# A change to a kernel

A Trainium2 kernel in raw Bass. Each change is traced through the code before it is run; then its result is given, and at the end why.

## The inputs

From the reference program:

~~~python
kernel_name = 'mk_decoder_postln_d2_seqx_r4_847a3f'
~~~

The reference program's inputs, by name, type and shape:

~~~text
x: float32 [16, 128, 512]
ctx_512: float32 [16, 128, 128]
L0_attn_wq: float32 [512, 512]
L0_attn_bq: float32 [512]
L0_attn_wk: float32 [128, 512]
L0_attn_bk: float32 [128]
L0_attn_wv: float32 [128, 512]
L0_attn_bv: float32 [128]
L0_attn_wo: float32 [512, 512]
L0_attn_bo: float32 [512]
L0_xattn_Wq: float32 [2048, 512]
L0_xattn_w_kc_q: float32 [16, 128, 384]
L0_xattn_w_kc_kv: float32 [16, 128, 128]
L0_xattn_W_qr: float32 [16, 384, 64]
L0_xattn_W_kr: float32 [16, 128, 64]
L0_xattn_Wo: float32 [512, 2048]
L0_ffn_w1: float32 [1408, 512]
L0_ffn_w2: float32 [1408, 512]
L0_ffn_w3: float32 [512, 1408]
L1_attn_Wqkv: float32 [512, 1536]
L1_attn_bqkv: float32 [1536]
L1_attn_Wout: float32 [512, 512]
L1_attn_bout: float32 [512]
L1_attn_slopes: float32 [16]
L1_xattn_Wq: float32 [512, 512]
L1_xattn_Wkv_expand: float32 [1024, 128]
L1_xattn_Wout: float32 [512, 512]
L1_ffn_gate_weight: float32 [8, 512]
L1_ffn_gate_up_weights: float32 [8, 704, 512]
L1_ffn_down_weights: float32 [8, 512, 352]
L1_ffn_shared_gate_up: float32 [1408, 512]
L1_ffn_shared_down: float32 [512, 704]
~~~

## The kernel

This version passes the check below. Parts that the changes do not touch are left out, as marked.

~~~python
import concourse.bass as bass
from concourse import mybir
from contextlib import ExitStack
F32 = mybir.dt.float32
F32R = mybir.dt.float32r
U32 = mybir.dt.uint32
ALU = mybir.AluOpType
ACT = mybir.ActivationFunctionType
AX = mybir.AxisListType.X
P = 128
B = 16
DM = 512
C = DM // P
GT = 4
G = B // GT
N = GT * P
H = 16
D = DM // H
KV = 4
XH = 16
XR = 64
# ... lines 22 to 24 left out
E = 8
# ... lines 26 to 35 left out
class Stats:
    def __init__(self, sb, i):
        self.six, self.mv = sb(f"six{i}", [P, 6]), sb(f"mv{i}", [P, 2])
        self.ve, self.rs, self.spare = sb(f"ve{i}", [P, 1]), sb(f"rs{i}", [P, 1]), sb(f"spare{i}", [P, 2])
class Transposer:
    def __init__(self, S, xth, xtl, sem, bank_of):
        self.S, self.xth, self.xtl, self.bank_of = S, xth, xtl, bank_of
        self.full, self.hi, self.lo = sem("xt_full"), sem("xt_hi"), sem("xt_lo")
    def on_pe(self, pe, t):
        S = self.S
# ... lines 46 to 51 left out
    def on_dve(self, dve, t):
        dve.wait_ge(self.hi, t + 1)
        cols = slice(t * P, (t + 1) * P)
        dve.tensor_tensor(self.xtl[:, :, cols], four(self.S.bank[self.bank_of(t)]), f32(self.xth[:, :, cols]),
                          ALU.subtract).then_inc(self.lo, 1)
class Chain:
    def __init__(self, eng, sem):
        self.eng, self.sem, self.base, self.k = eng, sem, 0, 0
    def mark(self, ins):
        ins.then_inc(self.sem, 1)
        self.k += 1
        return self.base + self.k
    def link(self, ins):
        self.eng.wait_ge(self.sem, self.mark(ins))
    def wait(self, value):
        self.eng.wait_ge(self.sem, value)
    def turn(self, start, g, per):
        self.base, self.k = start + g * per, 0
def products(pe, out, wh, wl, xh, xl, first, last, **kw):
    pe.matmul(out, wh, xh, start=first, stop=False, **kw)
    pe.matmul(out, wh, xl, start=False, stop=False, **kw)
    return pe.matmul(out, wl, xh, start=False, stop=last, **kw)
class Ahead:
    def __init__(self, ctx, nc):
        words = DM + 3 * P + 3 * XR + P + DM
        sb = lambda n, shape, dt=F32: ctx.enter_context(nc.sbuf_tensor(f"ahead_{n}", shape, dt))
        self.krh, self.krl = sb("krh", [P, XH * XR], F32R), sb("krl", [P, XH * XR], F32R)
        self.kv = sb("kv", [P, B, P])
# ... lines 80 to 85 stand in the diff
        self.xgh, self.xgl = sb("xgh", [P, C, N], F32R), sb("xgl", [P, C, N], F32R)
        self.wqh, self.wql = sb("wqh", [P, C, DM], F32R), sb("wql", [P, C, DM], F32R)
        self.decay_kv = [sb(n, [P, C, DM], F32R) for n in ("wkh", "wkl", "wvh", "wvl")]
        first, second, third, fourth = self.decay_kv
        self.causal_kv = [first[:, i:i + 1, :] for i in range(C)]
        self.causal_o = (second, fourth)
        self.cgh, self.cgl = third[:, 0, :], third[:, 1, :]
        self.qt, self.kt = sb("qt", [P, 2, C, N]), sb("kt", [P, 2, C, N])
        self.v = sb("v", [P, 2, GT, H * D])
class Phase:
    def __init__(self, nc, name):
        self.nc, self.name, self.ctx, self.sems = nc, name, ExitStack(), []
    def __enter__(self):
        return self
    def sb(self, name, shape, dt=F32):
        return self.ctx.enter_context(self.nc.sbuf_tensor(f"{self.name}_{name}", shape, dt))
    def sem(self, name):
        self.sems.append(self.ctx.enter_context(self.nc.semaphore(f"{self.name}_{name}")))
        return self.sems[-1]
# ... lines 105 to 132 left out
def norm_stats(dve, ch, row, st, S):
    dve.tensor_copy(st.spare[:, 0:1], S.mhalf[:, :])
    ch.link(dve.bn_stats(out=st.six[:, :], in_=row))
    dve.tensor_copy(st.spare[:, 1:2], S.mhalf[:, :])
    ch.link(dve.bn_aggr(out=st.mv[:, :], in_=st.six[:, :]))
    return dve.tensor_scalar(st.ve[:, :], st.mv[:, 1:2], EPS, None, ALU.add)
def attention_phase(nc, S, kind, w):
    nk = 1 if kind == "gqa" else C
    kc = 1 if kind == "causal" else C
    vw = (KV if kind == "gqa" else H) * D
    soft = kind != "decay"
    bias = kind != "causal"
    scale = D ** -0.5
    NPP = 2 if soft else 4
    with Phase(nc, kind) as phase:
        sb, sem = phase.sb, phase.sem
        if kind == "gqa":
# ... lines 150 to 155 left out
        else:
            xgh, xgl, wqh, wql = S.pair.xgh, S.pair.xgl, S.pair.wqh, S.pair.wql
            qt, kt, v = S.pair.qt, S.pair.kt, S.pair.v
            wkh, wkl, wvh, wvl = S.pair.decay_kv if kind == "decay" else S.pair.causal_kv
        if kind == "causal":
            woh, wol = S.pair.causal_o
        else:
            woh, wol = sb("woh", [P, C, DM], F32R), sb("wol", [P, C, DM], F32R)
# ... lines 164 to 169 stand in the diff
            sums, rec = sb("sums", [P, 2, H]), sb("rec", [P, 2, H])
            spread = sb("spread", [P, DM])
            rts, on = sb("rts", [P, DM]), sb("on", [P, 2, DM])
            maskr, identr = sb("maskr", [P, P], F32R), sb("identr", [P, P], F32R)
        if kind == "causal":
            cs = sb("cs", [P, B, P])
        if kind != "gqa":
            cgh, cgl = S.pair.cgh, S.pair.cgl
            nkh, nkl, nvh, nvl = S.pair.causal_kv
        if bias:
            bqk = sb("bqk", [P, 8])
            bvr = sb("bvr", [P, 1 if kind == "gqa" else vw])
            bor = sb("bor", [P, DM])
        if kind == "gqa":
# ... lines 184 to 187 left out
        if kind == "decay":
# ... lines 189 to 203 left out
        x_in = [sem(f"x_in{g}") for g in range(G)]
# ... lines 205 to 208 left out
        pp_full, pp_hi, free_d, free_a = sem("pp_full"), sem("pp_hi"), sem("free_d"), sem("free_a")
# ... lines 210 to 212 left out
        ve_done, rs_done, dve_chain, act_chain = sem("ve_done"), sem("rs_done"), sem("dve_chain"), sem("act_chain")
# ... lines 214 to 278 left out
        dve_frees = {e: k + 1 for k, e in enumerate(by_dve)}
# ... lines 280 to 283 left out
        def wait_freed(eng, e):
            if e in act_frees:
                eng.wait_ge(free_a, act_frees[e])
            else:
                eng.wait_ge(free_d, dve_frees[e])
# ... lines 289 to 303 left out
        def _(sp):
# ... lines 305 to 309 left out
            for p, (src, hi, lo) in enumerate(pieces):
# ... lines 311 to 320 left out
                if kind == "gqa" and p >= 1:
                    sp.dma_start(S.X[:, p * GT:(p + 1) * GT, :], S.x_dram[:, p * GT:(p + 1) * GT, :]).then_inc(x_in[p], 16)
# ... lines 323 to 327 left out
            if kind == "gqa":
# ... lines 329 to 334 left out
            if kind == "decay":
                sp.wait_ge(zero_set, 1)
                with sp.Fori(0, SLOTS // P) as i:
                    for slots in (S.x_slots, S.y_slots):
                        rows = slots.rearrange("(i p) n -> i p n", p=P)[bass.ds(i, 1)].rearrange("o p n -> (o p) n")
                        sp.dma_start(rows, zeros[:, :]).then_inc(slots_zero, 16)
# ... lines 341 to 343 left out
                sp.wait_ge(pp_full, place[("v", G - 1, GT - 1)] + 1)
                sp.wait_ge(s_full, 2 * (B - GT))
                sp.dma_start(next_q, S.cross["q"].rearrange("p c n -> p (c n)")).then_inc(next_q_in, 16)
                for i, n in enumerate("kv"):
                    sp.dma_start(next_kv[:, i, :], S.cross[n].rearrange("p c n -> p (c n)")).then_inc(next_kv_in, 16)
        @block.gpsimd
# ... lines 350 to 355 stand in the diff
                pool.wait_ge(pp_full, place[("x", b, h)] + 1)
# ... lines 357 to 362 stand in the diff
                if what == "x" and bias and k > plan.index(("S", 0, 0)):
                    bias_row(b, h)
                elif what == "rec":
                    pool.wait_ge(rec_done, b + 1)
                    if b >= 1:
# ... lines 368 to 374 stand in the diff
        @block.scalar
        def _(act):
            ac = Chain(act, act_chain)
            if kind == "gqa":
# ... lines 379 to 382 left out
            def split(p):
                src, hi, lo = pieces[p]
                n = src.shape[1] * src.shape[2]
                if kind == "gqa" and p == 1:
# ... lines 387 to 391 left out
            def split_q():
                for c in range(C):
                    if kind == "gqa":
# ... lines 395 to 399 left out
            def constants():
                if soft:
# ... lines 402 to 404 left out
                    act.activation(maskr[:, :], (S.tril if kind == "gqa" else S.causal)[:, :], ACT.Copy).then_inc(const_hi, 1)
# ... lines 406 to 480 left out
        def _(dve):
            ch = Chain(dve, dve_chain)
            def split(p):
# ... lines 484 to 491 left out
                dve.tensor_tensor(flat(lo), whole, f32(flat(hi)), ALU.subtract).then_inc(ws_lo, 1)
            def constants():
                if kind == "decay":
                    dve.wait_ge(const_hi, 1)
                    upper16 = S.upper[:, :].unsqueeze(1).broadcast_to((P, H, P))
                    ch.link(dve.tensor_tensor(dec[:, :, :], dec[:, :, :], upper16, ALU.mult))
            def normalize(b):
                s = st[b % 2]
                row = S.X[:, b, :]
                dve.wait_ge(rs_done, b + 1)
                dve.tensor_scalar(row, row, s.mv[:, 0:1], s.rs[:, 0:1], ALU.subtract, ALU.mult).then_inc(x_normed, 1)
            def split_q():
                for c in range(C):
                    dve.wait_ge(wq_hi, c + 1)
                    if kind == "gqa":
# ... lines 507 to 510 left out
                    dve.tensor_tensor(wql[:, c, :], whole, f32(wqh[:, c, :]), ALU.subtract).then_inc(wq_lo, 1)
                if n_loads:
                    dve.wait_ge(const_in, 16 * n_loads)
            def biases():
                ch.link(dve.tensor_tensor(bt[:, :], bqk[:, :], brp[:, 0, :], ALU.mult))
                ch.link(dve.tensor_tensor(bsw[:, :], bsw[:, :], brp[:, 1, :], ALU.mult))
                ch.link(dve.tensor_tensor(bqk[:, :], bsw[:, :], bt[:, :], ALU.add))
# ... lines 518 to 523 stand in the diff
                        dve.tensor_tensor(wql[:, c, :], next_q[:, c * DM:(c + 1) * DM], f32(wqh[:, c, :]),
                                          ALU.subtract).then_inc(next_q_lo, 1)
                elif what == "nwkv":
                    for i, (hi, lo) in enumerate(((nkh, nkl), (nvh, nvl))):
                        dve.wait_ge(next_kv_hi, i + 1)
                        dve.tensor_tensor(lo[:, 0, :], next_kv[:, i, :], f32(hi[:, 0, :]), ALU.subtract).then_inc(next_kv_lo, 1)
                elif what == "wo":
                    dve.wait_ge(ws_hi, 1)
                    dve.tensor_tensor(flat(wol), ws[1], f32(flat(woh)), ALU.subtract).then_inc(ws_lo, 1)
                elif what in "qkv" and b == 0 and h == 0:
                    if what == "q":
                        split_q()
                        if kind == "gqa":
                            biases()
                    split("qkv".index(what) + 1)
                    if what == "v":
                        constants()
                if e in dve_frees:
                    if what == "out" and b:
                        normalize(b - 1)
                    dve.wait_ge(pp_full, place[e] + 1)
                bank = bank_of(e) if e in place else None
                if what == "nq":
                    dve.tensor_scalar(qt[:, 0, h, :], bank, scale, None, ALU.mult).then_inc(free_d, 1)
                elif what == "nk":
                    dve.tensor_copy(kt[:, 0, h, :], bank).then_inc(free_d, 1)
                elif what == "nv":
                    dve.tensor_copy(v[:, 0, h, :], bank).then_inc(free_d, 1)
                elif what in ("x", "c", "nx", "nc"):
# ... lines 553 to 555 left out
                    dve.tensor_tensor(lo, four(bank), f32(hi), ALU.subtract).then_inc(free_d, 1)
                elif what == "q":
# ... lines 558 to 564 left out
                    a.then_inc(free_d, 1)
                elif what == "k" and e in dve_frees:
# ... lines 567 to 571 left out
                    a.then_inc(free_d, 1)
                elif what == "v" and kind == "gqa" and h == 0:
                    dve.tensor_scalar(vt[:, :], bank, bvr[:, 0:1], None, ALU.add).then_inc(free_d, 1)
                elif what == "v" and kind == "gqa":
                    dve.tensor_copy(v[:, b % 2, :, :], four(bank)).then_inc(free_d, 1)
                elif what == "v":
# ... lines 578 to 582 left out
                    a.then_inc(free_d, 1)
# ... lines 584 to 586 left out
                elif what == "S":
                    dve.wait_ge(s_full, u + 1)
                    dve.tensor_tensor(pt[:, b % 2, 8 * h:8 * h + 8, :], unit_banks(h), dec[:, 8 * h:8 * h + 8, :],
                                      ALU.mult).then_inc(pt_done, 1)
                elif what == "kr":
                    dve.wait_ge(kr_hi, 1)
                    dve.tensor_tensor(S.ahead.krl[:, :], S.ahead.kr, f32(S.ahead.krh[:, :]), ALU.subtract).then_inc(kr_lo, 1)
                elif what == "T":
                    dve.wait_ge(pt_full, u + 1)
                    if kind == "gqa" and u == 2:
# ... lines 597 to 601 left out
                elif what == "pv" and soft:
                    dve.wait_ge(free_a, act_frees[("rt", b, 0)])
                    dve.tensor_tensor(on[:, b % 2, :], bank, rts[:, :], ALU.mult).then_inc(free_d, 1)
                elif what == "pv":
                    dve.wait_ge(pp_hi, hi_of[e])
                    dve.tensor_tensor(otl[:, b % 2, :], bank, f32(oth[:, b % 2, :]), ALU.subtract).then_inc(free_d, 1)
                elif what == "lo":
                    dve.wait_ge(oth_done, b + 1)
                    dve.tensor_tensor(otl[:, b % 2, :], on[:, b % 2, :], f32(oth[:, b % 2, :]),
                                      ALU.subtract).then_inc(otl_done, 1)
                elif what == "out":
                    row = S.X[:, b, :]
# ... lines 614 to 622 stand in the diff
                pe.wait_ge(turn_in, 16)
                for c in range(C):
# ... lines 625 to 635 left out
            if kind == "gqa":
                pe.wait_ge(S.ident_in, 16)
            for e in plan:
# ... lines 639 to 645 left out
                if what == "nx":
                    pe.wait_ge(x_normed, h + 1)
                    for c in range(C):
                        m = pe.transpose(bank[:, c * P:(c + 1) * P], S.X[:, h, c * P:(c + 1) * P], S.ident[:, :])
# ... lines 650 to 668 left out
                elif what == "x":
                    if kind == "gqa" and b == 0:
# ... lines 671 to 676 stand in the diff
                    if b == 1:
                        pe.wait_ge(x_in[0], 16)
                    for t in range(GT):
                        m = pe.transpose(bank[:, t * P:(t + 1) * P], cs[:, GT * b + t, :], S.ident[:, :])
                elif what in ("q", "k"):
                    if kind == "gqa" and e == ("q", 0, 0):
                        turn_weights()
                    if h == 0:
                        wait_freed(pe, ("c", b, 0) if what == "k" and kind == "causal" else ("x", b, GT - 1))
# ... lines 686 to 688 left out
                    src = [(cgh[:, :], cgl[:, :])] if what == "k" and kind == "causal" else \
                        [(xgh[:, c, :], xgl[:, c, :]) for c in range(C)]
                    for c, (xh, xl) in enumerate(src):
# ... lines 692 to 694 left out
                elif what == "v" and kind == "gqa":
# ... lines 696 to 711 left out
                elif what == "S":
# ... lines 713 to 723 left out
                    for j in range(4):
                        for x in range(2):
                            r = 2 * h + x
                            rows = slice(D * r, D * r + D)
# ... lines 728 to 746 left out
                elif what == "pv":
                    pe.wait_ge(pt_done, 2 * b + 2)
                    if not (kind == "causal" and b < GT):
                        wait_freed(pe, ("v", b // GT, 1 if kind == "gqa" else b % GT))
# ... lines 751 to 757 left out
                elif what == "out":
# ... lines 759 to 762 left out
                    if b == 0:
                        pe.wait_ge(ws_lo, 1 if kind == "causal" else 3)
# ... lines 765 to 771 left out
def latent_phase(nc, S, w):
    T = XH // 2
    GB = 2
    NG = B // GB
    NT = GB * P
    CB = DM + 3 * P + 3 * XR + P + DM
    with Phase(nc, "latent") as phase:
        sb, sem = phase.sb, phase.sem
        ahead2 = S.ahead.fold
        vl, vh = sb("vl", [P, XH, DM], F32R), sb("vh", [P, XH, DM], F32R)
        ch_, cl_ = sb("ch", [P, C, XH * XR], F32R), sb("cl", [P, C, XH * XR], F32R)
# ... lines 783 to 786 left out
        qt, kt = sb("qt", [P, 2, T, NT]), sb("kt", [P, 2, T, NT])
        pr, pt = sb("pr", [P, 8, P]), sb("pt", [P, 8, P])
        cth, ctl = sb("cth", [P, 2, N], F32R), sb("ctl", [P, 2, N], F32R)
# ... lines 790 to 795 stand in the diff
        last_use = [max((g for g in range(h) if staged[g] == staged[h]), default=None) for h in range(XH)]
        t1, t2 = pt[:, 0:4, :], pt[:, 4:8, :]
        turned = {("fv", 0, 0): [(0, 2)], ("q", 0, 0): [(2, 6)], ("q", 0, 1): [(6, 10), (10, 14)], ("fv", 9, 0): [(14, 16)]}
        turns = [rows for part in turned.values() for rows in part]
        kvr_in, kv_rot = sem("kvr_in"), sem("kv_rot")
        fold_in = S.fold_in + [sem(f"fold_in{i}") for i in range(2, 4)]
        pp_full, pp_hi, free_d, free_a = sem("pp_full"), sem("pp_hi"), sem("free_d"), sem("free_a")
        s_full, max_done, exp_done, p_norm = sem("s_full"), sem("max_done"), sem("exp_done"), sem("p_norm")
        pt_full, pt_done, out_done, y_free = sem("pt_full"), sem("pt_done"), sem("out_done"), sem("y_free")
        ct_full, ct_hi, ct_lo = sem("ct_full"), sem("ct_hi"), sem("ct_lo")
        ve_done, rs_done, dve_chain = sem("ve_done"), sem("rs_done"), sem("dve_chain")
# ... lines 807 to 810 left out
        units = [(0, 0), (1, 0), (0, 1), (1, 1)] + [(b, s) for b in range(GB, B) for s in range(2)]
        turn = {u: k for k, u in enumerate(units)}
        first = heads(0)[1:] + folds(0) + heads(0)[:1] + folds(1) + ks(0, 0, 1, 2, 3) + folds(2, 3) + qs(0, 0) + folds(4, 5, 6, 7) + qs(0, 1)
# ... lines 814 to 867 left out
        dve_frees = {e: k + 1 for k, e in enumerate(e for e in banked if e[0] != "fm")}
# ... lines 869 to 871 left out
        def wait_freed(eng, e):
            if e in act_frees:
                eng.wait_ge(free_a, act_frees[e])
            else:
                eng.wait_ge(free_d, dve_frees[e])
# ... lines 877 to 902 left out
        def wait_half_free(eng, e):
            what, b, i = e
            if what == "x" and i == 0 and b:
                eng.wait_ge(pp_full, place[("q", b - 1, 3)] + 1)
            if what == "c" and b:
                eng.wait_ge(pp_full, place[("k", b - 1, 3)] + 1)
# ... lines 909 to 911 left out
        def _(sp):
            for h in range(2, XH):
                if last_use[h] is not None:
                    sp.wait_ge(pp_full, place[("fc", last_use[h], 0)] + 1)
# ... lines 916 to 922 stand in the diff
        @block.scalar
        def _(act):
            act.dma_start(kvr[:, :, :], S.kv_rope).then_inc(kvr_in, 16)
            for e in plan:
# ... lines 927 to 940 left out
                elif what in ("E0", "E1"):
                    u = turn[(b, i)]
# ... lines 943 to 960 left out
        def _(dve):
            ch = Chain(dve, dve_chain)
            def rotate(lo, hi):
                n = hi - lo
                rows, a1, a2 = kv[:, lo:hi, :], t1[:, 0:n, :], t2[:, 0:n, :]
                for s in range(2):
                    to, fro = (slice(k * (P // 2), (k + 1) * (P // 2)) for k in (s, 1 - s))
                    sn = kvr[:, 1, to].unsqueeze(1).broadcast_to((P, n, P // 2))
                    a = dve.tensor_tensor(a1[:, :, to], rows[:, :, fro], sn, ALU.mult)
                ch.link(a)
                ch.link(dve.tensor_tensor(a2, rows, kvr[:, 0, :].unsqueeze(1).broadcast_to((P, n, P)), ALU.mult))
                dve.tensor_tensor(rows, a1, a2, ALU.add).then_inc(kv_rot, 1)
            def normalize(k, b):
                s = st[k % 2]
                row = S.X[:, b, :]
                dve.wait_ge(rs_done, k + 1)
# ... lines 977 to 982 stand in the diff
                        dve.wait_ge(kvr_in, 16)
# ... lines 984 to 989 stand in the diff
                    hi, lo = half_dst(*e)
                    dve.tensor_tensor(lo, half_src(what, S.bank[bank_no[e]]), f32(hi), ALU.subtract).then_inc(free_d, 1)
                elif e in ct_of:
# ... lines 993 to 996 left out
                    dve.tensor_tensor(ctl[:, x, :], S.bank[2 + x], f32(cth[:, x, :]), ALU.subtract).then_inc(ct_lo, 1)
                elif what in ("q", "k"):
                    dst = (qt if what == "q" else kt)[:, b % 2, 2 * i:2 * i + 2, :]
                    dve.wait_ge(pp_full, place[e] + 1)
                    dve.tensor_copy(dst, S.bank[bank_no[e]].rearrange("p (t n) -> p t n", n=NT)).then_inc(free_d, 1)
                elif what == "S":
                    dve.wait_ge(s_full, turn[(b, i)] + 1)
                    dve.tensor_reduce(nb[:, :], pair(0), AX, ALU.max, negate=True).then_inc(max_done, 1)
                elif what == "N":
                    dve.wait_ge(exp_done, turn[(b, i)] + 1)
                    ch.link(dve.reciprocal(rec[:, :], sums[:, :]))
                    dve.tensor_tensor(pr[:, :, :], pr[:, :, :], rec[:, :].unsqueeze(2).broadcast_to((P, 8, P)),
                                      ALU.mult).then_inc(p_norm, 1)
                elif what == "y":
                    k = ys[b] - 1
                    row = S.X[:, b, :]
                    if k:
# ... lines 1014 to 1022 stand in the diff
                what, b, i = e
                if e in place:
                    bank = S.bank[bank_no[e]]
                    if ahead[e] is not None:
                        wait_freed(pe, ahead[e])
                if what == "c":
                    pe.wait_ge(kv_rot, 1 if b == 0 else len(turns))
# ... lines 1030 to 1035 stand in the diff
                    wq, kcq, wqr, kckv, wo = folded(staged[b])
                    pe.wait_ge(fold_in[staged[b]], 16 * rounds[b])
                    for c in range(3):
# ... lines 1039 to 1064 left out
                elif what == "S":
# ... lines 1066 to 1071 left out
                    wait_freed(pe, ("q", b // GB, 2 * i + 1))
                    wait_freed(pe, ("k", b // GB, 2 * i + 1))
                    tok = slice((b % GB) * P, (b % GB + 1) * P)
                    for j in range(4):
                        for x in range(2):
                            rows = slice(XR * x, XR * (x + 1))
# ... lines 1078 to 1091 left out
                elif what in ("ct0", "ct1"):
                    x = int(what == "ct1")
                    pe.wait_ge(pt_done, turn[(b, i)] + 1)
                    pe.matmul(S.bank[2 + x], kv[:, b, :], pt[:, 4 * x:4 * x + 4, :].rearrange("p j t -> p (j t)"),
                              start=True, stop=True).then_inc(ct_full, 1)
                elif what in ("out0", "out1"):
                    x = int(what == "out1")
                    pe.wait_ge(ct_lo, 2 * turn[(b, i)] + x + 1)
                    if b < GB:
                        wait_freed(pe, ("fv", 8 * i + 7, 0))
                    elif i == 0 and x == 0:
                        pe.wait_ge(y_free, ys[b - 2])
# ... lines 1104 to 1112 left out
def ternary_ffn_phase(nc, S, w):
    J = NF0
    with Phase(nc, "ternary") as phase:
        sb, sem = phase.sb, phase.sem
# ... lines 1117 to 1120 left out
        below = sb("below", [P, 3, DM])
        tot, thr = sb("tot", [P, 3]), sb("thr", [P, 3, 2])
# ... lines 1123 to 1128 stand in the diff
        below_done, quant = sem("below_done"), sem("quant")
        gate_full, up_full, sig_done = sem("gate_full"), sem("up_full"), sem("sig_done")
        hf_done, hh_done, hl_done = sem("hf_done"), sem("hh_done"), sem("hl_done")
        down_done, y_free = sem("down_done"), sem("y_free")
        ve_done, rs_done, dve_chain = sem("ve_done"), sem("rs_done"), sem("dve_chain")
# ... lines 1134 to 1137 left out
        def over_tokens(eng, body):
            body(0, True)
            with eng.Fori(1, G) as g:
# ... lines 1141 to 1147 left out
        @block.gpsimd
        def _(pool):
# ... lines 1150 to 1161 stand in the diff
                                       op=ALU.pow).then_inc(rs_done, 1)
        @block.scalar
        def _(act):
            for t in range(GT):
                xt.on_act(act, t)
            def body(g, first):
                for j in range(J + 1):
                    if j < J:
# ... lines 1170 to 1173 left out
                        if first:
# ... lines 1175 to 1183 left out
        def _(dve):
            ch = Chain(dve, dve_chain)
# ... lines 1186 to 1188 left out
            for m in range(3):
                for s in range(2):
                    sign = 0.5 if s == 0 else -0.5
                    dve.tensor_scalar(thr[:, m, s:s + 1], yb[0][:, m:m + 1], sign / (F0 * DM), sign * 1e-8,
                                      ALU.mult, ALU.add).then_inc(thr_done, 1)
            dve.wait_ge(thr_done, 6)
            def compare(j):
                for m in range(3):
                    dve.wait_ge(below_done, 3 * j + m + 1)
                    dve.scalar_tensor_tensor(out=wq[:, j, m, :], in0=raw[:, j % RB, m, :], scalar=thr[:, m, 0:1],
                                             in1=below[:, m, :], op0=ALU.is_gt, op1=ALU.subtract).then_inc(quant, 1)
# ... lines 1200 to 1202 left out
            def stats(g, i):
                norm_stats(dve, ch, S.X[:, g * GT + i, :], st[i], S).then_inc(ve_done, 1)
            def normalize(g, i):
                row = S.X[:, g * GT + i, :]
                dve.wait_ge(rs_done, g * GT + (i + 1))
                dve.tensor_scalar(row, row, st[i].mv[:, 0:1], st[i].rs[:, 0:1], ALU.subtract, ALU.mult)
            def body(g, first):
                if not first:
                    ch.turn(0, g - 1, 2 * GT)
                for j in range(J + 1):
                    if first and j < J:
# ... lines 1214 to 1217 left out
                    if j < J:
# ... lines 1219 to 1222 left out
                        dve.tensor_tensor(hf[:, j % 2, :], sg[:, j % 2, :], up[j % 2][:, :], ALU.mult).then_inc(hf_done, 1)
                    if j >= 1:
# ... lines 1225 to 1230 stand in the diff
                        stats(g - 1, j - 1)
                    if not first and GT < j <= 2 * GT:
                        normalize(g - 1, j - GT - 1)
                for i in range(GT):
                    row = S.X[:, g * GT + i, :]
                    dve.wait_ge(down_done, g * (J * GT) + ((J - 1) * GT + i + 1))
# ... lines 1237 to 1247 stand in the diff
            pe.matmul(yb[0][:, 0:3], S.ones_f[:, :], tot[:, :], start=True, stop=True).then_inc(total, 1)
            for t in range(GT):
# ... lines 1250 to 1252 left out
            def body(g, first):
                toks = bass.ds(g * N, N)
                def ups(dst, m, j):
                    if first:
                        pe.wait_ge(quant, 3 * j + m + 1)
                    for c in range(C):
                        for n, x in enumerate((xth, xtl)):
# ... lines 1260 to 1262 left out
                def down(j):
                    pe.wait_ge(hl_done, g * J + (j + 1))
                    if first:
                        pe.wait_ge(quant, 3 * j + 3)
                    for i in range(GT):
                        for n, h in enumerate((hh, hl)):
# ... lines 1269 to 1271 left out
                for j in range(J):
                    if j >= 2:
                        pe.wait_ge(sig_done, g * J + (j - 1))
                    ups(gate[j % 2], 0, j).then_inc(gate_full, 1)
                    if j >= 2:
# ... lines 1277 to 1282 stand in the diff
                    if j >= 2:
                        down(j - 2)
                    if first and j >= 2 and beside[j]:
# ... lines 1286 to 1289 left out
                if first:
# ... lines 1291 to 1293 left out
def shared_ffn_phase(nc, S, w):
# ... lines 1295 to 1303 left out
    with Phase(nc, "shared") as phase:
        sb, sem = phase.sb, phase.sem
# ... lines 1306 to 1318 left out
        before, past = scratch[:, 0, :], scratch[:, :, :].rearrange("p a n -> p (a n)")[:, 0:TILES * E].rearrange("p (i e) -> p i e", e=E)
# ... lines 1320 to 1333 left out
        down_done, y_free = sem("down_done"), sem("y_free")
# ... lines 1335 to 1372 left out
        def _(pool):
            pool.wait_ge(slots_done, 1)
            for t in range(B):
                for k in range(2):
                    at = bass.IndirectOffsetOnAxis(ap=S.pos[:, k * B + t:k * B + t + 1], axis=0)
                    pool.indirect_dma_start(S.x_slots, at, S.X[:, t, :], None).then_inc(scattered, 16)
# ... lines 1379 to 1419 left out
        def _(dve):
# ... lines 1421 to 1424 left out
            def low_part(s, cuts, k, done):
                dve.wait_ge(w_hi, done + k + 1)
                a, z = cuts[k], cuts[k + 1]
                dve.tensor_tensor(wel[:, s, a:z], raw[:, a:z], f32(weh[:, s, a:z]), ALU.subtract).then_inc(w_lo, 1)
# ... lines 1429 to 1439 left out
            dve.tensor_tensor(lg[:, :, :], lg[:, :, :], b8(mx[:, :]), ALU.subtract).then_inc(diff_done, 1)
# ... lines 1441 to 1505 left out
            def body(s, last):
                if s == 1:
                    low_part(0, [0, WE], 0, B_DONE)
                for m in halves(dve, s):
                    t = m * Q
                    def sums(gg):
                        if s == 0:
                            dve.wait_ge(scattered, m * (2 * 16 * 2 * GT) + (gg + 1) * 16 * 2 * GT)
                        for i in range(GT):
                            row = S.X[:, bass.ds(m * (2 * GT) + (gg * GT + i), 1), :].rearrange("p a n -> p (a n)")
                            dve.wait_ge(down_done, t * GT + GT * (2 * Q * s) + (gg * J * GT + (J - 1) * GT + i + 1))
                            dve.tensor_tensor(row, row, yb[i][:, :], ALU.add).then_inc(y_free, 1)
                    for q in range(Q + 1):
                        if q >= 1:
                            b, r = (q - 1) % 2, rows_of(s, q - 1)
                            dve.wait_ge(hh_done, t + (2 * Q * s + q))
                            dve.tensor_tensor(hl[r, b, :], hf[r, b, :], f32(hh[r, b, :]), ALU.subtract).then_inc(hl_done, 1)
# ... lines 1523 to 1526 left out
                        if q < Q:
# ... lines 1528 to 1536 left out
                            dve.tensor_tensor(hf[r, q % 2, :], sg[r, q % 2, :], risen[r, :], ALU.mult).then_inc(hf_done, 1)
# ... lines 1538 to 1545 left out
        def _(pe):
# ... lines 1547 to 1582 left out
            def body(s, last):
                for m in halves(pe, s):
# ... lines 1585 to 1587 left out
                    def down(q):
# ... lines 1589 to 1592 left out
                        if j == 0 and q:
                            pe.wait_ge(y_free, m * (2 * GT) + (B * s + (q // J) * GT))
# ... lines 1595 to 1627 left out
def expert_ffn_phase(nc, S, w):
# ... lines 1629 to 1635 left out
    with Phase(nc, "expert") as phase:
        sb, sem = phase.sb, phase.sem
# ... lines 1638 to 1646 left out
        six, mv = sb("six", [P, B, 6]), sb("mv", [P, B, 2])
        ve, rs, shift = (sb(n, [P, B]) for n in ("ve", "rs", "shift"))
# ... lines 1649 to 1663 left out
        six_done, mv_done, ve_done, rs_done = sem("six_done"), sem("mv_done"), sem("ve_done"), sem("rs_done")
        shift_done, x_done, stored = sem("shift_done"), sem("x_done"), sem("stored")
        def rows(t, i):
# ... lines 1667 to 1670 left out
        def _(sp):
            def load(i):
                sp.dma_start(xin[:, i % NX, :], rows(S.x_slots, i)).then_inc(x_in[i % NX], 16)
            def load_score(i):
                sp.dma_start(sc[:, i % NX:i % NX + 1], rows(S.s_slots, i)).then_inc(s_in[i % NX], 16)
# ... lines 1676 to 1681 left out
            for i in range(TILES):
# ... lines 1683 to 1686 left out
                sp.dma_start(rows(S.y_slots, i), ys[:, i % 2, :]).then_inc(y_out[i % 2], 16)
                if i + NX < TILES:
                    load_score(i + NX)
            for t in range(B):
                sp.wait_ge(x_done, t + 1)
                sp.dma_start(S.out_dram[:, t, :], S.X[:, t, :]).then_inc(stored, 16)
            sp.wait_ge(stored, 16 * B)
        @block.gpsimd
        def _(pool):
# ... lines 1696 to 1725 left out
            def norm(k):
                lo, hi = sets[k]
                pool.wait_ge(ve_done, k + 1)
                pool.tensor_tensor(out=rs[:, lo:hi], in0=ve[:, lo:hi], in1=S.mhalf[:, :].broadcast_to((P, hi - lo)),
                                   op=ALU.pow).then_inc(rs_done, 1)
            pool.wait_ge(w_ready, E)
            landed(E - 2)
            for t in range(B):
                pool.indirect_dma_start(S.X[:, t, :], None, S.y_slots, slots(t), compute_op=ALU.add).then_inc(low_added[t], 16)
# ... lines 1735 to 1775 left out
        def _(dve):
            def tokens(i):
# ... lines 1778 to 1780 left out
                dve.tensor_tensor(xgl[:, i % 2, :, :], four(tr), f32(xgh[:, i % 2, :, :]), ALU.subtract).then_inc(tr_lo, 1)
            tokens(0)
            for i in range(TILES):
# ... lines 1784 to 1787 left out
                dve.tensor_tensor(hf[:, i % 2, :], sg[:, i % 2, :], up[i % 2][:, 0:F1], ALU.mult).then_inc(hf_done, 1)
# ... lines 1789 to 1793 left out
                dve.tensor_tensor(htl[:, i % 2, :], ht[:, 0:HW], f32(hth[:, i % 2, :]), ALU.subtract).then_inc(ht_lo, 1)
            def spread(k):
                lo, hi = sets[k]
                dve.wait_ge(mv_done, hi)
                dve.tensor_scalar(ve[:, lo:hi], mv[:, lo:hi, 1], EPS, None, ALU.add).then_inc(ve_done, 1)
            def shifts(k):
                lo, hi = sets[k]
                dve.wait_ge(rs_done, k + 1)
                dve.scalar_tensor_tensor(out=shift[:, lo:hi], in0=mv[:, lo:hi, 0], scalar=-1.0, in1=rs[:, lo:hi],
                                         op0=ALU.mult, op1=ALU.mult).then_inc(shift_done, 1)
            ends = [hi - 1 for lo, hi in sets]
            for n in range(B + 2):
                if n < B:
                    dve.wait_ge(low_added[n], 16)
                    dve.wait_ge(yg_in[n], 16)
                    dve.tensor_tensor(S.X[:, n, :], S.X[:, n, :], yg[n], ALU.add).then_inc(high_added, 1)
                if 1 <= n <= B:
                    dve.wait_ge(high_added, n)
                    dve.bn_stats(out=six[:, n - 1, :], in_=S.X[:, n - 1, :]).then_inc(six_done, 1)
                if n >= 2:
                    dve.wait_ge(six_done, n - 1)
                    dve.bn_aggr(out=mv[:, n - 2, :], in_=six[:, n - 2, :]).then_inc(mv_done, 1)
# ... lines 1816 to 1878 left out
def build(nc, a, out, phases=6):
    with ExitStack() as ctx:
        S = Shared()
        def sb(n, shape, dt=F32):
            return ctx.enter_context(nc.sbuf_tensor(n, shape, dt))
        S.psum = ctx.enter_context(nc.psum_tensor("banks", [P, 8, N], F32))
        S.bank = [S.psum[:, i, :] for i in range(8)]
        S.X = sb("X", [P, B, DM])
        S.ident, S.ones_f = sb("ident", [P, P]), sb("ones_f", [P, P])
        S.mhalf, S.iota = sb("mhalf", [P, 1]), sb("iota", [P, E])
        S.warm = sb("warm", [P, 1])
        S.tern_part = sb("tern_part", [P, 3 * G])
        S.dist = sb("dist", [P, P])
        S.x_dram = a[""]["x"].rearrange("b p n -> p b n")
        S.ctx_dram = a[""]["ctx"].rearrange("b p n -> p b n")
        S.out_dram = out.rearrange("b p n -> p b n")
        S.x_slots, S.y_slots = (nc.dram_tensor(n, (SLOTS, DM), F32).ap() for n in ("x_slots", "y_slots"))
        S.pos, S.free_at = sb("pos", [P, 2 * B], U32), sb("free_at", [P, E], U32)
        S.landed_at = sb("landed_at", [P, E], U32)
        S.s_slots = nc.dram_tensor("s_slots", (SLOTS, 1), F32).ap()
        S.ring, S.owner1 = sb("ring", [P, TILES], U32), sb("owner1", [P, TILES], U32)
        S.score = sb("score", [P, 2 * B])
        S.ternary = a["ternary"]["w"]
        S.rope_turn, S.rope_cols, S.kv_rope = a[""]["rope_turn"], a[""]["rope_cols"], a[""]["kv_rope"]
        S.latent = a["latent"]
        masks = ctx.enter_context(ExitStack())
        S.tril, S.upper, S.causal = (masks.enter_context(nc.sbuf_tensor(n, [P, P], F32)) for n in ("tril", "upper", "causal"))
        loaded, S.ones_set = ctx.enter_context(nc.semaphore("tables_in")), ctx.enter_context(nc.semaphore("ones_set"))
        S.x0_in = [ctx.enter_context(nc.semaphore(f"x0_in{i}")) for i in range(GT)]
        S.fold_in = [ctx.enter_context(nc.semaphore(f"fold_in{i}")) for i in range(2)]
        S.loaded, S.ident_in, S.kv_in = loaded, ctx.enter_context(nc.semaphore("ident_in")), ctx.enter_context(nc.semaphore("kv_in"))
        ahead = ctx.enter_context(ExitStack())
        S.ahead = Ahead(ahead, nc)
        S.tables = [(S.tril, a[""]["tril"]), (S.upper, a[""]["upper"]), (S.causal, a[""]["causal"]), (S.dist, a[""]["dist"]), (S.iota, a[""]["iota"])]
        with nc.Block() as block:
            @block.sync
            def _(sp):
                for i in range(GT):
                    sp.dma_start(S.X[:, i, :], S.x_dram[:, i, :]).then_inc(S.x0_in[i], 16)
# ... lines 1918 to 1936 left out
        S.pair, S.cross = Pair(pair, nc), a["cross1"]
# ... lines 1938 to 1958 left out
def layouts(i):
# ... lines 1960 to 1962 left out
    def rows(t):
# ... lines 1964 to 1968 left out
    turn = lambda t: t.reshape(KV, H // KV, D, -1).transpose(1, 0, 2, 3).reshape(DM, -1)
# ... lines 1970 to 2008 left out
def tables():
# ... lines 2010 to 2031 left out
    o = {"expert.route": route, "ident": np.eye(P), "tril": np.where(d >= 0, 1.0, 0.0), "upper": np.where(d <= 0, 1.0, 0.0),
         "causal": np.where(d >= 0, 0.0, -1e38), "dist": np.maximum(-d, 0), "iota": np.tile(np.arange(E), (P, 1)),
# ... lines 2034 to 2050 left out
~~~

## The check

Each version is built for the chip and then run in the instruction-level simulator with its race detector on. The run must end, and the outputs must be finite and agree with the reference within bounds. A version can fail by a data race, a semaphore race, a deadlock, NaN or inf, wrong values, a read of memory that it has not written, or a refusal by the build. The simulator fills memory that was never written with NaN and refuses most reads of bytes that still belong to an earlier tile. The race detector takes semaphore waits and drains, with what follows from them, as order. Queue order serves between TensorE's matmuls and transposes, except in the row-tile case below; on another engine it does not order a compute instruction's write after an earlier compute instruction's read, whatever the distance. It also counts as data races, when nothing orders them, two engines on one PSUM bank and 32-partition quadrant, reads included; two matmuls from different row tiles of one tiling mode into one bank and quadrant; and two Pool instructions in which different Q7 cores both read or both write the same 16 partitions, the cores being counted from each operand's start partition. A wait on an engine's compute instruction covers its earlier compute instructions. Most reads of SBUF or PSUM bytes last written under another tensor's name are refused, padding included.

## Change 1, to the kernel above

~~~diff
--- before.py
+++ after.py
@@ -80,6 +80,27 @@
         self.folds = ExitStack()
         self.fold = [self.folds.enter_context(nc.sbuf_tensor(f"ahead_fold{i}", [P, words], F32)) for i in range(2)]
         self.kr = self.fold[1][:, 0:XH * XR]
+class Late:
+    def __init__(self, S, sb, sem, rows):
+        self.S, self.rows = S, rows
+        self.st = [Stats(sb, f"_late{i}") for i in range(len(rows))]
+        self.ve, self.rs, self.chain, self.normed = sem("late_ve"), sem("late_rs"), sem("late_chain"), sem("late_normed")
+    def on_dve_stats(self, dve):
+        ch = Chain(dve, self.chain)
+        for st, row in zip(self.st, self.rows):
+            norm_stats(dve, ch, self.S.X[:, row, :], st, self.S).then_inc(self.ve, 1)
+    def on_pool(self, pool):
+        for k, st in enumerate(self.st):
+            pool.wait_ge(self.ve, k + 1)
+            pool.tensor_tensor(out=st.rs[:, :], in0=st.ve[:, :], in1=self.S.mhalf[:, :], op=ALU.pow).then_inc(self.rs, 1)
+    def on_dve_normalize(self, dve):
+        for k, (st, row) in enumerate(zip(self.st, self.rows)):
+            dve.wait_ge(self.rs, k + 1)
+            x = self.S.X[:, row, :]
+            dve.tensor_scalar(x, x, st.mv[:, 0:1], st.rs[:, 0:1], ALU.subtract, ALU.mult).then_inc(self.normed, 1)
+    def wait_row(self, eng, row):
+        if row in self.rows:
+            eng.wait_ge(self.normed, self.rows.index(row) + 1)
 class Pair:
     def __init__(self, ctx, nc):
         sb = lambda n, shape, dt=F32: ctx.enter_context(nc.sbuf_tensor(f"pair_{n}", shape, dt))
@@ -164,6 +185,8 @@
         pt = sb("pt", [P, 2, H, P])
         oth, otl = sb("oth", [P, 2, DM], F32R), sb("otl", [P, 2, DM], F32R)
         st = [Stats(sb, i) for i in range(2)]
+        late = Late(S, sb, sem, {"gqa": [], "decay": list(range(B - GT, B)), "causal": [B - 1]}[kind])
+        normed_here = B if kind == "causal" else B - 1
         if soft:
             pr = sb("pr", [P, 2, 8, P])
             nb = sb("nb", [P, 2, 8])
@@ -350,6 +373,8 @@
         def _(pool):
             if kind == "decay":
                 pool.memset(zeros[:, :], 0.0).then_inc(zero_set, 1)
+            if kind == "causal":
+                late.on_pool(pool)
             if bias:
                 pool.wait_ge(const_in, 16 * n_loads)
             def bias_row(b, h):
@@ -357,6 +382,8 @@
                 row = S.X[:, GT * b + h, :]
                 pool.tensor_tensor(out=row, in0=row, in1=bor[:, :], op=ALU.add).then_inc(x_biased, 1)
             for k, (what, b, h) in enumerate(plan):
+                if kind == "decay" and (what, b, h) == ("q", 0, 1):
+                    late.on_pool(pool)
                 if bias and (what, b, h) == ("S", 0, 0):
                     for _, g, i in [e for e in plan[:k] if e[0] == "x"]:
                         bias_row(g, i)
@@ -368,7 +395,7 @@
                         pool.wait_ge(pp_full, place[("rt", b - 1, 0)] + 1)
                     by_head = rec[:, b % 2, :].rearrange("p (r j) -> p j r", j=4).unsqueeze(3).broadcast_to((P, 4, 4, D))
                     pool.tensor_copy(spread[:, :].rearrange("p (j r d) -> p j r d", r=4, d=D), by_head).then_inc(spread_done, 1)
-                elif what == "out":
+                elif what == "out" and b < normed_here:
                     pool.wait_ge(ve_done, b + 1)
                     pool.tensor_tensor(out=st[b % 2].rs[:, :], in0=st[b % 2].ve[:, :], in1=S.mhalf[:, :],
                                        op=ALU.pow).then_inc(rs_done, 1)
@@ -518,6 +545,10 @@
             for e in plan:
                 what, b, h = e
                 u = 2 * b + h
+                if e == {"decay": ("q", 0, 1), "causal": ("x", 1, 0)}.get(kind):
+                    late.on_dve_stats(dve)
+                if e == {"decay": ("q", 0, 3), "causal": ("S", 0, 0)}.get(kind):
+                    late.on_dve_normalize(dve)
                 if what == "nwq":
                     for c in range(C):
                         dve.wait_ge(next_q_hi, c + 1)
@@ -614,9 +645,11 @@
                     if bias:
                         dve.wait_ge(x_biased, b + 1)
                     dve.tensor_tensor(row, row, bank, ALU.add).then_inc(free_d, 1)
-                    dve.wait_ge(free_d, dve_frees[e])
-                    norm_stats(dve, ch, row, st[b % 2], S).then_inc(ve_done, 1)
-            normalize(B - 1)
+                    if b < normed_here:
+                        dve.wait_ge(free_d, dve_frees[e])
+                        norm_stats(dve, ch, row, st[b % 2], S).then_inc(ve_done, 1)
+            if normed_here == B:
+                normalize(B - 1)
         @block.tensor
         def _(pe):
             def turn_weights():
@@ -671,6 +704,7 @@
                         pe.wait_ge(S.x0_in[h], 16)
                     elif kind == "gqa" and h == 0:
                         pe.wait_ge(x_in[b], 16)
+                    late.wait_row(pe, GT * b + h)
                     for c in range(C):
                         m = pe.transpose(bank[:, c * P:(c + 1) * P], S.X[:, GT * b + h, c * P:(c + 1) * P], S.ident[:, :])
                 elif what == "c":
@@ -790,6 +824,7 @@
         fm = sb("fm", [P, 2, XR])
         nb, sums, rec = sb("nb", [P, 8]), sb("sums", [P, 8]), sb("rec", [P, 8])
         st = [Stats(sb, i) for i in range(2)]
+        late = Late(S, sb, sem, [B - 1])
         fold = [t[:, :] for t in ahead2] + [t[:, 1, :, :].rearrange("p t n -> p (t n)")[:, 0:CB] for t in (qt, kt)]
         staged = [h % 4 if h < 8 else 2 + h % 2 for h in range(XH)]
         rounds = [sum(staged[g] == staged[h] for g in range(h + 1)) for h in range(XH)]
@@ -916,7 +951,8 @@
                 sp.dma_start(fold[staged[h]], w["fold"][h]).then_inc(fold_in[staged[h]], 16)
         @block.gpsimd
         def _(pool):
-            for k in range(B):
+            late.on_pool(pool)
+            for k in range(B - 1):
                 pool.wait_ge(ve_done, k + 1)
                 pool.tensor_tensor(out=st[k % 2].rs[:, :], in0=st[k % 2].ve[:, :], in1=S.mhalf[:, :],
                                    op=ALU.pow).then_inc(rs_done, 1)
@@ -977,6 +1013,8 @@
                 dve.tensor_scalar(row, row, s.mv[:, 0:1], s.rs[:, 0:1], ALU.subtract, ALU.mult)
             for e in plan:
                 what, b, i = e
+                if e == ("q", 0, 0):
+                    late.on_dve_stats(dve)
                 for rows in turned.get(e, ()):
                     if rows[0] == 0:
                         dve.wait_ge(S.kv_in, 16)
@@ -984,6 +1022,8 @@
                     else:
                         dve.wait_ge(kv_rot, turns.index(rows))
                     rotate(*rows)
+                if e == ("q", 0, 0):
+                    late.on_dve_normalize(dve)
                 if e in hi_of:
                     dve.wait_ge(pp_hi, hi_of[e])
                     wait_half_free(dve, e)
@@ -1014,9 +1054,9 @@
                         normalize(k - 1, [c for c in ys if ys[c] == k][0])
                     dve.wait_ge(out_done, 2 * turn[(b, 1)] + 2)
                     dve.tensor_tensor(row, row, S.bank[6 + b % 2], ALU.add).then_inc(y_free, 1)
-                    dve.wait_ge(y_free, k + 1)
-                    norm_stats(dve, ch, row, st[k % 2], S).then_inc(ve_done, 1)
-            normalize(B - 1, B - 1)
+                    if k < B - 1:
+                        dve.wait_ge(y_free, k + 1)
+                        norm_stats(dve, ch, row, st[k % 2], S).then_inc(ve_done, 1)
         @block.tensor
         def _(pe):
             for e in plan:
@@ -1030,6 +1070,7 @@
                     for t in range(GB):
                         m = pe.transpose(bank[:, t * P:(t + 1) * P], kv[:, GB * b + t, :], S.ident[:, :])
                 elif what == "x":
+                    late.wait_row(pe, GB * b + i)
                     for c in range(C):
                         m = pe.transpose(bank[:, c * P:(c + 1) * P], S.X[:, GB * b + i, c * P:(c + 1) * P], S.ident[:, :])
                 elif what == "fm":
@@ -1123,6 +1164,7 @@
         sg, hf = sb("sg", [P, 2, N]), sb("hf", [P, 2, N])
         hh, hl = sb("hh", [P, 2, N], F32R), sb("hl", [P, 2, N], F32R)
         st = [Stats(sb, i) for i in range(GT)]
+        late = Late(S, sb, sem, [B - 1])
         gate, up, yb = S.bank[0:2], S.bank[2:4], S.bank[4:8]
         raw_in = [sem(f"raw_in{b}") for b in range(RB)]
         summed, total, thr_done = sem("summed"), sem("total"), sem("thr_done")
@@ -1150,12 +1192,14 @@
             pool.wait_ge(thr_done, 6)
             for j in range(J):
                 pool.wait_ge(raw_in[j % RB], 16 * (j // RB + 1))
+                if j == 2:
+                    late.on_pool(pool)
                 for m in range(3):
                     if j:
                         pool.wait_ge(quant, 3 * (j - 1) + m + 1)
                     pool.tensor_scalar(below[:, m, :], raw[:, j % RB, m, :], thr[:, m, 1:2], None,
                                        ALU.is_lt).then_inc(below_done, 1)
-            with pool.Fori(0, G) as g:
+            with pool.Fori(0, G - 1) as g:
                 for i in range(GT):
                     pool.wait_ge(ve_done, g * GT + (i + 1))
                     pool.tensor_tensor(out=st[i].rs[:, :], in0=st[i].ve[:, :], in1=S.mhalf[:, :],
@@ -1225,6 +1269,10 @@
                         q = (j - 1) % 2
                         dve.wait_ge(hh_done, g * J + j)
                         dve.tensor_tensor(hl[:, q, :], hf[:, q, :], f32(hh[:, q, :]), ALU.subtract).then_inc(hl_done, 1)
+                    if first and j == 1:
+                        late.on_dve_stats(dve)
+                    if first and j == 3:
+                        late.on_dve_normalize(dve)
                     if first and j + 2 < J:
                         compare(j + 2)
                     if not first and 1 <= j <= GT:
@@ -1237,11 +1285,6 @@
                     dve.tensor_tensor(row, row, yb[i][:, :], ALU.add).then_inc(y_free, 1)
                 dve.wait_ge(y_free, g * GT + GT)
             over_tokens(dve, body)
-            ch.turn(0, G - 1, 2 * GT)
-            for i in range(GT):
-                stats(G - 1, i)
-            for i in range(GT):
-                normalize(G - 1, i)
         @block.tensor
         def _(pe):
             pe.wait_ge(summed, 1)
@@ -1277,6 +1320,7 @@
                         pe.wait_ge(hf_done, g * J + (j - 1))
                     if first:
                         for t in beside[j]:
+                            late.wait_row(pe, t)
                             xt.on_pe(pe, t)
                         if j == 2:
                             pe.wait_ge(xt.lo, 2 * GT)
~~~

### Trace

1. Hunks in order.
 - Class `Late`: own `Stats` per row, semaphores `late_ve`, `late_rs`, `late_chain`, `late_normed`; it touches `S.X` rows and `S.mhalf`.
 - Attention: `late` holds no rows for gqa, 12 to 15 for decay and 15 for causal; `normed_here` is 16 for causal, else 15.
 - Attention Pool: `late.on_pool` at the start (causal) or at `("q", 0, 1)` (decay); the pow is skipped for the last `out` unless causal.
 - Attention DVE: stats and normalize at fixed plan entries; the last row's stats and normalize are dropped unless causal.
 - Attention PE: `wait_row` before the x transposes.
 - Latent: rows [15]; Pool runs late first, then 15 rounds; DVE works around `("q", 0, 0)`; PE waits for the row.
 - Ternary: rows [15]; Pool runs late at j == 2, and its Fori shrinks to G-1 = 3; DVE runs stats at j == 1 and normalize at j == 3; the tail for rows 12 to 15 is removed; PE waits per `t`.

2. Which phase takes which unfinished row? Ternary no longer finishes rows 12 to 15, and decay's list has exactly four rows, `range(B - GT, B)`. gqa and decay leave only row 15; latent, ternary and causal each take only row 15. This fits the order gqa, latent, ternary, decay, causal, shared. Causal runs `normalize(B - 1)` itself, and shared has no `Late`. The calls in `build` are left out, but each list matches one producer in this order.

3. Are `Late`'s internals ordered? For row k, `norm_stats` copies to `spare`, then `ch.link(dve.bn_stats(...))` and `ch.link(dve.bn_aggr(...))` wait on `late_chain` at 1 and 2 (then 3 and 4, up to 8 in decay). So `six` is complete before `bn_aggr` reads it, and `mv` before `ve`. Pool waits `late_ve >= k+1` before it reads `ve`, and DVE waits `late_rs >= k+1` before it reads `rs`. The in-place `tensor_scalar` writes the row that `bn_stats` read, and the link has already waited on that read. The operands are SBUF only, so Pool's lack of PSUM access is respected.

4. gqa. Its `late` is empty, and `{...}.get("gqa")` gives None, which no plan entry equals. The counts are 15 `ve_done` increments for b = 0 to 14 and 15 Pool rounds. `normalize(b - 1)` at b = 15 waits `rs_done >= 15`, which is met. The removed `wait_ge(free_d, ...)` served only the removed stats. Row 15 leaves biased, added and raw.

5. Latent. Pool waits `late_ve >= 1` first. Does DVE depend on Pool before that increment? The earlier plan entries are fv and fc work; Pool's other product here is `rs_done`, used at y entries. At `("q", 0, 0)` DVE issues the stats, rotates rows (2, 6), then waits `late_rs >= 1`, which Pool supplies without needing anything further. PE reads row 15 at x with 2*7+1, after `wait_row` waits `late_normed >= 1`. For y entries, k = 0 to 14 give 15 `ve_done`, and k = 15 still calls `normalize(14, ...)`, waiting `rs_done >= 15`. The counts agree.

6. Ternary, Pool side. The loop is

 `pool.wait_ge(raw_in[j % RB], ...)`, `if j == 2: late.on_pool(pool)`, then `for m in range(3): ... .then_inc(below_done, 1)`.

 Trip j = 0 brings `below_done` to 3 and trip j = 1 brings it to 6. At j = 2 Pool first runs `pool.wait_ge(self.ve, 1)`. Only after that and the pow does it issue the comparison that brings `below_done` to 7.

7. Ternary, DVE side. Who increments `late_ve`? Only `late.on_dve_stats(dve)`, under `if first and j == 1`. What does DVE wait on before that? `over_tokens` calls `body(0, True)`. At j = 0, `if j >= 1` is false, both late tests are false, and then `if first and j + 2 < J: compare(j + 2)` is reached. That line stands at the loop's own level, outside `if j >= 1`, so `compare(2)` is called at j = 0.

 `compare(2)` begins with `dve.wait_ge(below_done, 3 * j + m + 1)`, which is 3*2+0+1 = 7.

8. Is J above 2? The body normalizes a group for `GT < j <= 2 * GT`, that is j = 5 to 8, within `range(J + 1)`, so J is at least 8. The guard 0 + 2 < J holds.

9. Could anything else bring `below_done` to 7 or `late_ve` to 1? `below_done` is incremented only by Pool's `tensor_scalar` with `ALU.is_lt`, six times before the stopped trip. `late_ve` is this phase's semaphore, and its sole increment is at DVE j = 1. The hidden lines inside the j = 0 body cannot move the printed `compare(2)` after j = 1. The hidden lines ahead of `compare(2)`, presumably comparisons 0 and 1, need at most `below_done` 6 and supply `quant` 6. Pool at j = 2 does not even reach its `quant` wait.

 The cycle is therefore: DVE in `compare(2)` waits for Pool's seventh `below_done`; Pool waits for `late_ve`; DVE would raise that one trip later. Engines run their streams in order, and a wait at the head of a stream holds all behind it. No schedule breaks this.

10. Remaining ternary places. Without the cycle, DVE's normalize at j = 3 would wait on `late_rs`, supplied at Pool j = 2. PE's `wait_row(pe, t)` acts only for t = 15. The shrunken Fori of 3 matches stats for g-1 = 0, 1, 2, 12 increments in all. The removed `ch.turn(0, G - 1, 2 * GT)` belonged to the removed tail.

11. Decay. Pool reaches `("q", 0, 1)` before the bias rows that start at `("S", 0, 0)`. DVE issues stats at `("q", 0, 1)` and normalizes at `("q", 0, 3)`. A bias add on rows 12 to 15 waits `pp_full` of a transpose that itself follows `late_normed`, so it cannot come early. The plan is hidden, but these entries belong to group 0 and the rows to group 3.

12. Causal. Pool runs late at the start; DVE's stats at `("x", 1, 0)` precede its normalize at `("S", 0, 0)`. PE reads row 15 at x, group 3, behind the row wait. Growth in SBUF is about 48 bytes per `Stats` before padding; the totals cannot be formed from the printed lines.

13. Weighing. gqa and latent show no earlier fault, and the ternary cycle holds on every schedule. The forecast is that the run stops in ternary's first token group, with DVE waiting at `below_done` 7 and Pool at `late_ve` 1, a deadlock.

Verdict before the run: it deadlocks (chance of passing: 3 in 100).

### Result

The version deadlocked.

~~~text
DeadlockException: Deadlock detected!
simulate(): machine quiescent with 38 timeline(s) still parked — deadlock:
  core 0 I-7766: parked on SemWait { wait: SyncWait { sync_type: semaphore, id: 202, ant_name: Some("ternary_quant"), wait_mode: sem_ge_imm, wait_value: Some(9), wait_reg: None }, receive_overhead_ns: 0 }
  core 0 I-7793: parked on SemWait { wait: SyncWait { sync_type: semaphore, id: 191, ant_name: Some("ternary_late_ve"), wait_mode: sem_ge_imm, wait_value: Some(1), wait_reg: None }, receive_overhead_ns: 35 }
  core 0 I-7906: parked on SemWait { wait: SyncWait { sync_type: semaphore, id: 203, ant_name: Some("ternary_gate_full"), wait_mode: sem_ge_imm, wait_value: Some(3), wait_reg: None }, receive_overhead_ns: 4 }
  core 0 I-8129: parked on SemWait { wait: SyncWait { sync_type: semaphore, id: 201, ant_name: Some("ternary_below_done"), wait_mode: sem_ge_imm, wait_value: Some(7), wait_reg: None }, receive_overhead_ns: 7 }
[cut]
~~~

## Trying a fix

Steps 6 to 9 found this cycle: `ternary_below_done` 7 is DVE's `compare(2)`, `ternary_late_ve` 1 is Pool's late wait; the list is cut. The added `if j == 2:` sets it off. Pool must finish trip 2 first; at trip 3 DVE's stats precede `compare(3)`.

~~~diff
--- before.py
+++ after.py
@@ -1193,5 +1193,5 @@
             for j in range(J):
                 pool.wait_ge(raw_in[j % RB], 16 * (j // RB + 1))
-                if j == 2:
+                if j == 3:
                     late.on_pool(pool)
                 for m in range(3):
~~~

Pool's trip 2 now brings `below_done` to 9, so `compare(2)` ends and DVE raises `late_ve` at j == 1, before `compare(3)` asks for 10. Pool's trip 3 then supplies `late_rs` ahead of DVE's j == 3. No count or space changes. Risks: row 15 in an early hidden `beside` entry, or a fault in decay or causal, neither reached yet. Both look unlikely. Chance of passing: 86 in 100.

The patched version passed the check.

The run confirms the repair in the simulator; the patched version was not run on a chip. It cures the fault: Pool's pow moves one trip later, and no part of the change is given up. The forecast's "neither reached yet" rests on a phase order inferred from a left-out `build`, and its view of `beside` on left-out lines. The pass shows only that no fault there met the check.

## Why change 1 failed

The rule comes from the code: each engine takes its own stream in order, so a wait must not stand ahead of an increment that its own supplier needs first. Before the change Pool's comparisons of trip 2 waited for nothing that DVE raises in `compare(2)` or after it: their `quant` waits end at 6. A chip would be harmed too: the debugging page of the Trainium skill names an unsatisfiable set of semaphore waits as a cause of hangs.

The trace in hindsight. The verdict before the run was right. Step 7 decided it, by placing `compare(2)` at DVE j = 0, ahead of the stats at j = 1; step 6 supplied Pool's side, and step 9 closed the cycle. One sentence is too narrow: step 5 calls latent's earlier plan entries fv and fc work, while the printed `first` also puts `ks(0, 0, 1, 2, 3)` before `qs(0, 0)`. It does not touch the verdict, since the DVE branch printed for k waits on `pp_full`, which is not a Pool product. Step 9 guessed that the left-out lines ahead of `compare(2)` compare units 0 and 1; the park at 7 agrees with it. Step 2 inferred the phase order with `build` left out, and steps 11 and 12 placed decay's and causal's entries with the plan left out. The patched version, which differs only in the Pool trip, passed, so neither guess hid a fault that the check finds.

To carry over. When a handshake between two engines is put inside their streams, above all in loops where one runs work ahead (`compare(j + 2)` at trip j), write both streams out in order and check that neither waits for an increment of the other before giving one that the other needs in order to reach that increment.
